# A change to a kernel

A Trainium2 kernel in raw Bass. Each change is traced through the code before it is run; then its result is given, and at the end why.

## The inputs

From the reference program:

~~~python
kernel_name = 'mk_conv_seq_d1_conv_nhwc512_a6ee92'
_drawn_inputs = setup_inputs
def setup_inputs(seed: int = 0):
    np.random.seed(seed)
    _w = jnp.asarray
    def _rec_inputs():
        import jax
        import jax.numpy as jnp
        _gk = jax.random.key(seed)
        x = 7.22e-05 + 1 * jax.random.normal(jax.random.fold_in(_gk, 1), (16, 32, 32, 512), jnp.float32)
        return x
    x = _rec_inputs()
    def _L0_conv_setup():
        import jax, jax.numpy as jnp
        import numpy as np
        N_HEADS = 8
        D_HEAD = 64
        SCALE = D_HEAD ** (-0.5)
        key = jax.random.key(seed)
        k1, k2, k3 = jax.random.split(key, 3)
        B, H, W, C = (16, 32, 32, 512)
        ft = jax.random.normal(k1, (B, H, W, C), dtype=jnp.float32)
        w_qkv = jax.random.normal(k2, (C, N_HEADS * D_HEAD * 3), dtype=jnp.float32) * C ** (-0.5)
        b_qkv = jnp.zeros((N_HEADS * D_HEAD * 3,), dtype=jnp.float32)
        w_out = jax.random.normal(k3, (N_HEADS * D_HEAD, C), dtype=jnp.float32) * (N_HEADS * D_HEAD) ** (-0.5)
        b_out = jnp.zeros((C,), dtype=jnp.float32)
        return {'ft': ft, 'w_qkv': w_qkv, 'b_qkv': b_qkv, 'w_out': w_out, 'b_out': b_out}
    _L0_conv_all = _L0_conv_setup()
    _L0_conv_in = {k: v for k, v in _L0_conv_all.items() if k in ('w_qkv', 'b_qkv', 'w_out', 'b_out', )}
    del _L0_conv_all
    return {
        "x": x,
        "L0_conv_w_qkv": _L0_conv_in["w_qkv"],
        "L0_conv_b_qkv": _L0_conv_in["b_qkv"],
        "L0_conv_w_out": _L0_conv_in["w_out"],
        "L0_conv_b_out": _L0_conv_in["b_out"],
    }
def setup_inputs(seed=0):
    import zlib
    import numpy as np
    out = dict(_drawn_inputs(seed))
    spreads = {'L0_conv_b_qkv': (0.0, 0.1), 'L0_conv_b_out': (0.0, 0.1)}
    factors = {}
    for name, (base, spread) in spreads.items():
        noise = np.random.default_rng([zlib.crc32(name.encode()), seed]).standard_normal(out[name].shape)
        drawn = base * np.exp(spread * noise) if base else spread * noise
        out[name] = jnp.asarray(drawn.astype(out[name].dtype))
    for name, factor in factors.items():
        out[name] = (out[name] * factor).astype(out[name].dtype)
    return out
~~~

## The kernel

This version passes the check below. Parts that the changes do not touch are left out, as marked.

~~~python
import math
from contextlib import ExitStack
import concourse.bass as bass
from concourse import mybir
P = 128
BATCH, HEIGHT, WIDTH, CH = 16, 32, 32, 512
TOKENS = HEIGHT * WIDTH
HEADS, DIM = 8, 64
SCALE = DIM ** -0.5
PROB_BIAS = 8 * math.log(2)
QKV = 3 * DIM
TOKEN_TILES = TOKENS // P
CH_TILES = CH // P
HALF = 512
HALVES = TOKENS // HALF
Q_TILES = HALF // P
UNITS = HEADS * HALVES
UNIT = 4
STEPS = UNITS * UNIT
KEYS_PER_STEP = 2
X_SLOTS, Y_SLOTS, O_SLOTS, HI_SLOTS, LO_SLOTS = 3, 3, 3, 4, 2
W_PARTS, X_PARTS = 4, HALVES * CH_TILES
V_GROUP = HEADS // 2
V_WIDTH = 2 * DIM + 2
PV_W = DIM + 1
SCORE_BANKS, PV_BANK, RING_BANKS, FILL_BANKS = (0, 1, 2), 6, (4, 5), (3, 7)
SCORE_TILES = STEPS * KEYS_PER_STEP
TERMS = 3 * CH_TILES
FIRST_SLOT, LAST_SLOT, BEGIN_SLOT = -17, STEPS + 39, -8
X_SPLIT_SLOT = (-17, -16, -15, -15, -14, -13, -12, -11)
O_TRANSPOSE_SLOT = (62, 64, 65, 67, 68, 69, 70, 72)
PROJECT_PARTS = (((66, 0, TERMS),), ((67, 0, TERMS),), ((68, 0, TERMS),), ((69, 0, TERMS),), ((71, 0, TERMS),),
                 ((74, 0, 6), (76, 6, TERMS)), ((99, 0, 6), (100, 6, TERMS)), ((103, 0, TERMS),))
V_SLOT = ((-13, -12, -11, -9, -6, -5, -4, -3), (11, 15, 18, 20, 23, 26, 28, 31))
Y_BIAS_SLOT = (54, 56, 58, 67, 69, 71, 73, 76)
FIRST_V_SLOT = (-6, -5, -5, -4, -4, -3, -1, 0)
LAST_O_TRANSPOSE_SLOT = (62, 62, 62, 64, 66, 66, 67, 68)
LAST_PROJECT_SLOT = (63, 63, 64, 65, 66, 67, 68, 69)
LAST_Y_BIAS_SLOT = (54, 55, 56, 57, 58, 59, 67, 68)
LAST_Y_SLOTS = Y_SLOTS + X_SLOTS
W_OUT_SLOT, BIAS_SLOT = 1, 10
def qk_parts(b, h, half):
    begin = 8 * (h - 1)
    if h == 0 and b == 0:
        return [(begin + half, 0, TERMS)]
    if half == 1:
        return [(begin, 0, 6), (begin + 1, 6, TERMS)]
    if h == 2:
        return [(begin - 2, 0, TERMS)]
    return [(begin - 3, 0, 4), (begin - 2, 4, TERMS)]
MAX_TILES = (((0,), (1,)), ((2,), (3,)), ((4, 5), (6,)), ((7,), ()))
def v_slot(b, group, t):
    return FIRST_V_SLOT[t] if b == 0 and group == 0 else V_SLOT[group][t]
def project_parts(b, t):
    return ((LAST_PROJECT_SLOT[t], 0, TERMS),) if b == BATCH - 1 else PROJECT_PARTS[t]
def fills_of_slot(b, c):
    parts = []
    for h in range(HEADS):
        for half in range(HALVES):
            parts += [(("qk", h, half), first, last) for at, first, last in qk_parts(b, h, half) if at == c]
    for group in range(2):
        parts += [(("v", group, t), 0, TERMS) for t in range(TOKEN_TILES) if v_slot(b, group, t) == c]
    parts += [(("project", t), first, last) for t in range(TOKEN_TILES) for at, first, last in project_parts(b, t) if at == c]
    if b == 0 and c == BIAS_SLOT:
        parts.append((("bias", 0), 0, TERMS))
    return parts
def completed_in_slot(b, c):
    return [w for w, _, last in fills_of_slot(b, c) if last == TERMS]
def ring_early(c):
    u, at = divmod(c + 5, UNIT)
    return [("row_max", u, n // 2, n % 2) for n in MAX_TILES[at][0]] if 0 <= u < UNITS else []
def ring_late(c):
    u, at = divmod(c + 5, UNIT)
    if not 0 <= u < UNITS:
        return []
    return [("row_max", u, n // 2, n % 2) for n in MAX_TILES[at][1]] + ([("shift", u)] if at == 3 else [])
def transposes_of_slot(b, c):
    slot = LAST_O_TRANSPOSE_SLOT if b == BATCH - 1 else O_TRANSPOSE_SLOT
    return [("o_transpose", t) for t in range(TOKEN_TILES) if slot[t] == c]
def y_biases_of_slot(b, c):
    slot = LAST_Y_BIAS_SLOT if b == BATCH - 1 else Y_BIAS_SLOT
    return [t for t in range(TOKEN_TILES) if slot[t] == c]
def x_splits_of_slot(c):
    return [n for n in range(X_PARTS) if X_SPLIT_SLOT[n] == c]
CANONICAL = range(FIRST_SLOT, LAST_SLOT + 1)
def rank(w):
    kind = w[0]
    if kind == "row_max":
        return (w[1] * Q_TILES + w[2]) * HALVES + w[3]
    if kind == "qk":
        return w[1] * HALVES + w[2]
    if kind == "v":
        return w[1] * TOKEN_TILES + w[2]
    return w[1]
PER_BATCH = {"row_max": UNITS * Q_TILES * HALVES, "shift": UNITS, "qk": HEADS * HALVES, "v": 2 * TOKEN_TILES,
             "o_transpose": TOKEN_TILES, "project": TOKEN_TILES, "bias": 1}
def in_order(of_slot):
    begun = []
    for b in range(BATCH):
        for c in CANONICAL:
            begun += [((STEPS * b + c, phase, b, n), b, w) for phase, work in enumerate(of_slot(b, c)) for n, w in enumerate(work)]
    return [(b, w) for _, b, w in sorted(begun)]
RING_ORDER = in_order(lambda b, c: (ring_early(c), ring_late(c)))
FILL_PIECES = in_order(lambda b, c: ([(w, 0, TERMS, c) for w in transposes_of_slot(b, c)],
                                     [(w, first, last, c) for w, first, last in fills_of_slot(b, c)]))
FILL_ORDER = [(b, w) for b, (w, first, _, _) in FILL_PIECES if first == 0]
EMPTIED_AFTER = {"qk": 1.7, "v": 1.0, "project": 1.1, "o_transpose": 0.8, "bias": 1.1}
def banks_in_turn():
    banks = {work: RING_BANKS[n % len(RING_BANKS)] for n, work in enumerate(RING_ORDER)}
    free = dict.fromkeys(FILL_BANKS, -100.0)
    for b, (w, first, last, c) in FILL_PIECES:
        if first == 0:
            banks[b, w] = min(FILL_BANKS, key=lambda k: free[k])
        free[banks[b, w]] = STEPS * b + c + (EMPTIED_AFTER[w[0]] if last == TERMS else STEPS)
    return banks
BANK_OF = banks_in_turn()
def before_in_bank():
    found, latest = {}, {}
    for order in (RING_ORDER, FILL_ORDER):
        for work in order:
            bank = BANK_OF[work]
            if bank in latest:
                found[work] = latest[bank]
            latest[bank] = work
    return found
BEFORE_IN_BANK = before_in_bank()
def score_bank(n):
    return SCORE_BANKS[n % len(SCORE_BANKS)]
POOL_STEPS = (0, 1, 2, 4, 5, 6)
def on_pool(s):
    return s % 8 in POOL_STEPS
def low_parts(g):
    whole, rest = divmod(g + 1, 8)
    return whole * sum(on_pool(t) == on_pool(g) for t in range(8)) + sum(on_pool(t) == on_pool(g) for t in range(rest))
SLOTS = [(g, [b for b in range(BATCH) if FIRST_SLOT <= g - STEPS * b <= LAST_SLOT + 2])
         for g in range(BEGIN_SLOT, STEPS * (BATCH - 1) + max(LAST_PROJECT_SLOT) + 3)]
def is_step(g):
    return 0 <= g < STEPS * BATCH
def attention_block(nc: bass.Bass, x, xT, w_qkv, b_qkv, w_out, b_out, out):
    f32, f32r, f16 = mybir.dt.float32, mybir.dt.float32r, mybir.dt.float16
    ALU, ACT, AX = mybir.AluOpType, mybir.ActivationFunctionType, mybir.AxisListType
    x_tok = x.rearrange("b h w c -> b (h w) c")
    out_tok = out.rearrange("b h w c -> b (h w) c")
    with ExitStack() as ctx:
        def sb(name, shape, dt):
            return ctx.enter_context(nc.sbuf_tensor(name, shape, dt))
        def sem(name):
            return ctx.enter_context(nc.semaphore(name))
# ... lines 149 to 156 left out
        x_in = sb("x_in", [P, X_SLOTS, HALF], f32)
        o_heads = sb("o_heads", [P, TOKEN_TILES, CH], f32)
# ... lines 159 to 165 left out
        p_lo = sb("p_lo", [P, LO_SLOTS, KEYS_PER_STEP, HALF], f16)
        y_tile = sb("y_tile", [P, Y_SLOTS, CH], f32)
        identity = sb("identity", [P, P], f32)
        qk_bias = sb("qk_bias", [P, HEADS], f32)
        v_bias = sb("v_bias", [P, CH_TILES], f32)
        out_bias = sb("out_bias", [P, CH], f32)
        max_parts = sb("max_parts", [P, 2, Q_TILES, 2], f32)
        row_max = sb("row_max", [P, 2, Q_TILES], f32)
        prob_bias = sb("prob_bias", [P, 1], f32)
        inv_sum = sb("inv_sum", [P, Q_TILES], f32)
        stage = o_heads
        zeros = oT_hi[:, 1, 0, :].bitcast(f32)
        bias_hi, bias_lo = oT_hi[:, 0, :, :], oT_lo[:, 0, :, :]
        psum = ctx.enter_context(nc.psum_tensor("psum", [P, 8, HALF], f32))
        pv = psum[:, PV_BANK, 0:Q_TILES * PV_W].rearrange("p (t e) -> p t e", e=PV_W)
        def bank(b, w):
            return psum[:, BANK_OF[b, w], :]
        def scores(g, n):
            return psum[:, score_bank(KEYS_PER_STEP * g + n), :]
        weights_in = [[sem(f"weights_in{k}_{c}") for c in range(CH_TILES)] for k in range(W_PARTS)]
        consts_in = sem("consts_in")
        w_hi_done = sem("w_hi_done")
        w_lo_done = sem("w_lo_done")
        bias_split = sem("bias_split")
        consts_ready = sem("consts_ready")
        fixed_ready = sem("fixed_ready")
        first_x_loaded = [sem(f"first_x_loaded{n}") for n in range(X_PARTS)]
        x_loaded = [sem(f"x_loaded{k}") for k in range(X_SLOTS)]
        y_loaded = [sem(f"y_loaded{t}") for t in range(TOKEN_TILES)]
        y_stored = [sem(f"y_stored{t}") for t in range(TOKEN_TILES)]
        y_biased = sem("y_biased")
        ready = {kind: sem(f"{kind}_ready") for kind in PER_BATCH}
        hi_done = {kind: sem(f"{kind}_hi_done") for kind in ("qk", "v", "o_transpose")}
        q_hi_done = sem("q_hi_done")
        k_lo_done = sem("k_lo_done")
        x_hi_done = sem("x_hi_done")
        x_lo_done = sem("x_lo_done")
        first_x_lo_done = sem("first_x_lo_done")
        done = {kind: sem(f"{kind}_done") for kind in PER_BATCH}
        max_joined = sem("max_joined")
        k_shift_ready = [sem(f"k_shift_ready{k}") for k in range(HALVES)]
        q_hi_hi_ready = [sem(f"q_hi_hi_ready{k}") for k in range(HALVES)]
        scores_ready = sem("scores_ready")
        exp_done = sem("exp_done")
        p_lo_ready = [sem(f"p_lo_ready{k}") for k in range(2)]
        DVE, POOL = False, True
# ... lines 212 to 217 left out
        def key_tile(step, n):
            return KEYS_PER_STEP * (step % UNIT) + n
        def wait(engine, semaphore, n):
            if n > 0:
                engine.wait_ge(semaphore, n)
        def wait_work(engine, signal, b, w):
            wait(engine, signal[w[0]], b * PER_BATCH[w[0]] + rank(w) + 1)
        def wait_low(engine, g):
            wait(engine, p_lo_ready[on_pool(g)], low_parts(g))
        def weight_part(part, c):
            if part < 3:
                return wqkv_hi[:, c, part * HALF:(part + 1) * HALF], wqkv_lo[:, c, part * HALF:(part + 1) * HALF]
            return wout_hi[:, c, :], wout_lo[:, c, :]
        def stage_slot(part, c):
            return (part * CH_TILES + c) % TOKEN_TILES
        def x_part(n):
            half, c = divmod(n, CH_TILES)
            cols = slice(half * HALF, (half + 1) * HALF)
            return xT_hi[:, c, cols], xT_lo[:, c, cols]
        def x_stage(b, n):
            if b == 0:
                return p_full[:, n // 2, n % 2, :] if n < CH_TILES else (y_tile[:, n - CH_TILES, :] if n < CH_TILES + Y_SLOTS
                                                                         else x_in[:, X_SLOTS - 1, :])
            return x_in[:, x_number(b, n) % X_SLOTS, :]
        def y_place(b, t):
            if b == BATCH - 1 and t % LAST_Y_SLOTS >= Y_SLOTS:
                return x_in[:, t % LAST_Y_SLOTS - Y_SLOTS, :]
            if b == BATCH - 1:
                return y_tile[:, t % LAST_Y_SLOTS, :]
            return y_tile[:, t % Y_SLOTS, :]
        def x_free(engine, b, n):
            if b > 0:
                wait_work(engine, ready, b - 1, ("qk", HEADS - 1, n // CH_TILES))
        def x_number(b, n):
            return b * X_PARTS + n
        def x_arrived(engine, b, n):
            if b == 0:
                engine.wait_ge(first_x_loaded[n], 16)
            else:
                slot = x_number(b, n) % X_SLOTS
                engine.wait_ge(x_loaded[slot], 16 * (x_number(b, n) // X_SLOTS + 1 - (X_PARTS + X_SLOTS - 1 - slot) // X_SLOTS))
        @block.sync
        def _(sp):
            w_view = w_qkv.rearrange("(c p) n -> p c n", p=P)
            wo_view = w_out.rearrange("(c p) n -> p c n", p=P)
            def weight_load(part, c):
                slot = stage_slot(part, c)
                if part >= 2:
                    sp.wait_ge(w_lo_done, (part - 2) * CH_TILES + c + 1)
                src = w_view[:, c, part * HALF:(part + 1) * HALF] if part < 3 else wo_view[:, c, :]
                sp.dma_start(stage[:, slot, :], src).then_inc(weights_in[part][c], 16)
            def x_load(b, n):
                half, c = divmod(n, CH_TILES)
                src = xT[b, c * P:(c + 1) * P, half * HALF:(half + 1) * HALF]
                if b == 0:
                    sp.dma_start(x_stage(b, n), src).then_inc(first_x_loaded[n], 16)
                else:
                    sp.wait_ge(first_x_lo_done, X_PARTS)
                    wait(sp, x_lo_done, x_number(b - 1, n) - X_SLOTS + 1)
                    sp.dma_start(x_stage(b, n), src).then_inc(x_loaded[x_number(b, n) % X_SLOTS], 16)
            for c in range(CH_TILES):
                weight_load(0, c)
                x_load(0, c)
            for n in range(CH_TILES, X_PARTS):
                x_load(0, n)
            for c in range(CH_TILES):
                weight_load(1, c)
            with nc.allow_non_contiguous_dma(reason="biases, once"):
                sp.dma_start(qk_bias[:, :], b_qkv.rearrange("(h e) -> e h", e=QKV)[0:P, :]).then_inc(consts_in, 16)
                for parity in range(2):
                    sp.dma_start(v_bias[parity * DIM:(parity + 1) * DIM, :],
                                 b_qkv.rearrange("(c h e) -> h e c", h=2, e=QKV)[parity, 2 * DIM:QKV, :]).then_inc(consts_in, 16)
            sp.dma_start(out_bias[:, :], b_out.rearrange("(o n) -> o n", o=1).broadcast_to([P, CH])).then_inc(consts_in, 16)
            for c in range(CH_TILES):
                weight_load(2, c)
            def copy_hi(b, h, half):
                cols = slice(half * HALF, (half + 1) * HALF)
                wait(sp, q_hi_done, PER_BATCH["qk"] * b + rank(("qk", h, half)) + 1)
                sp.dma_start(q_hi_hi[DIM:P, h % 2, cols].bitcast(f32),
                             q_hi_hi[0:DIM, h % 2, cols].bitcast(f32)).then_inc(q_hi_hi_ready[half], 16)
                wait_work(sp, hi_done, b, ("qk", h, half))
                sp.dma_start(k_shift[DIM:P, h % 2, cols].bitcast(f32),
                             k_lo_hi[DIM:P, h % 2, cols].bitcast(f32)).then_inc(k_shift_ready[half], 16)
            def y_load(b, t):
                if b == BATCH - 1 and t >= LAST_Y_SLOTS:
                    wait(sp, y_stored[t - LAST_Y_SLOTS], 16 * (b + 1))
                elif b == BATCH - 1 and t >= Y_SLOTS:
                    wait(sp, x_lo_done, (BATCH - 1) * X_PARTS)
                elif t >= Y_SLOTS:
                    wait(sp, y_stored[t - Y_SLOTS], 16 * (b + 1))
                else:
                    wait(sp, y_stored[max(u for u in range(TOKEN_TILES) if u % Y_SLOTS == t)], 16 * b)
                sp.dma_start(y_place(b, t), x_tok[b, t * P:(t + 1) * P, :]).then_inc(y_loaded[t], 16)
            def y_store(b, t):
                wait_work(sp, done, b, ("project", t))
                sp.dma_start(out_tok[b, t * P:(t + 1) * P, :], y_place(b, t)).then_inc(y_stored[t], 16)
            for g, batches in SLOTS:
                for b in batches:
                    c = g - STEPS * b
                    for w in completed_in_slot(b, c):
                        if w[0] == "qk":
                            copy_hi(b, w[1], w[2])
                        if b == 0 and w == ("qk", 0, 1):
                            for k in range(CH_TILES):
                                weight_load(3, k)
                            for n in range(X_SLOTS):
                                x_load(1, n)
                    for n in x_splits_of_slot(c):
                        ahead = x_number(b, n) + X_SLOTS
                        if X_PARTS + X_SLOTS <= ahead < BATCH * X_PARTS:
                            x_load(*divmod(ahead, X_PARTS))
                    for t in range(TOKEN_TILES):
                        if ("project", t) in completed_in_slot(b, c):
                            y_store(b, t)
                            if t + Y_SLOTS < TOKEN_TILES and b < BATCH - 1:
                                y_load(b, t + Y_SLOTS)
                            if b == BATCH - 1 and t + LAST_Y_SLOTS < TOKEN_TILES:
# ... lines 335 to 337 left out
            for t in range(TOKEN_TILES):
                sp.wait_ge(y_stored[t], 16 * BATCH)
        @block.gpsimd
        def _(pool):
            nc.gpsimd.memset(identity[:, :], 0.0).then_inc(consts_ready, 1)
            pool.wait_ge(consts_ready, 1)
            nc.gpsimd.affine_select(out=identity[:, :], in_=identity[:, :], compare_op=ALU.not_equal, fill=1.0,
                                    base=0, pattern=[[-1, P]], channel_multiplier=1).then_inc(consts_ready, 1)
            nc.gpsimd.memset(k_shift[0:DIM, :, :].bitcast(f32), 0.0).then_inc(zeroed, 1)
            nc.gpsimd.memset(q_shift[0:DIM, :, :].bitcast(f32), 0.0)
            pool.wait_ge(zeroed, 1)
            nc.gpsimd.memset(k_shift[0:Q_TILES, :, :].bitcast(f32), 1.0).then_inc(shift_rows_ready, 1)
            def x_lo(b, n):
                wait(pool, x_hi_done, x_number(b, n) + 1)
                hi, lo = x_part(n)
                nc.gpsimd.tensor_tensor(lo, x_stage(b, n), hi.bitcast(f32),
                                        ALU.subtract).then_inc(x_lo_done, 1)
            def step_lo(g):
                wait(pool, exp_done, KEYS_PER_STEP * (g + 1))
                wait(pool, pv_done, g + 1 - LO_SLOTS)
                nc.gpsimd.tensor_tensor(p_lo[:, g % LO_SLOTS, :, :], p_full[:, g % 2, :, :],
                                        p_hi[:, g % HI_SLOTS, :, :], ALU.subtract).then_inc(p_lo_ready[POOL], 1)
            def y_bias(b, t):
                if b == 0 and t == 0:
                    wait_work(pool, done, 0, ("bias", 0))
                wait(pool, y_loaded[t], 16 * (b + 1))
                nc.gpsimd.tensor_tensor(y_place(b, t), y_place(b, t), out_bias[:, :],
                                        ALU.add).then_inc(y_biased, 1)
            for g, batches in SLOTS:
                if is_step(g) and on_pool(g):
                    step_lo(g)
                for b in batches:
                    if b > 0:
                        for n in x_splits_of_slot(g - STEPS * b):
                            x_lo(b, n)
                    for t in y_biases_of_slot(b, g - STEPS * b):
                        y_bias(b, t)
        @block.tensor
        def _(pe):
            pe.wait_ge(consts_ready, 2)
            pe.wait_ge(fixed_ready, 1)
            def claim(b, w):
                if (b, w) in BEFORE_IN_BANK:
                    wait_work(pe, done, *BEFORE_IN_BANK[b, w])
            def three_terms(a_hi, a_lo, b_hi, b_lo):
                return [pair for c in range(CH_TILES) for pair in
                        ((a_hi(c), b_hi(c)), (a_hi(c), b_lo(c)), (a_lo(c), b_hi(c)))]
            def terms_of(w):
                if w[0] == "qk":
                    toks = slice(w[2] * HALF, (w[2] + 1) * HALF)
                    cols = slice(w[1] * QKV, w[1] * QKV + 2 * DIM)
                    return three_terms(lambda c: wqkv_hi[:, c, cols], lambda c: wqkv_lo[:, c, cols],
                                       lambda c: xT_hi[:, c, toks], lambda c: xT_lo[:, c, toks])
                if w[0] == "v":
                    toks = slice(w[2] * P, (w[2] + 1) * P)
                    heads = slice(w[1] * V_GROUP, (w[1] + 1) * V_GROUP)
                    def v_cols(weights):
                        return lambda c: weights[:, c, :].rearrange("p (h e) -> p h e", e=QKV)[:, heads, 2 * DIM:QKV]
                    return three_terms(lambda c: xT_hi[:, c, toks], lambda c: xT_lo[:, c, toks],
                                       v_cols(wqkv_hi), v_cols(wqkv_lo))
                if w[0] == "bias":
                    return three_terms(lambda c: bias_hi[:, c, :], lambda c: bias_lo[:, c, :],
                                       lambda c: wout_hi[:, c, :], lambda c: wout_lo[:, c, :])
                slot = w[1] % O_SLOTS
                return three_terms(lambda c: oT_hi[:, slot, c, :], lambda c: oT_lo[:, slot, c, :],
                                   lambda c: wout_hi[:, c, :], lambda c: wout_lo[:, c, :])
            def weights_for(w):
                last_col = {"qk": w[1] * QKV + 2 * DIM, "v": (w[1] + 1) * V_GROUP * QKV}
                return -(-last_col[w[0]] // HALF) if w[0] in last_col else W_PARTS
            def fill(b, w, first, last):
                if first == 0:
                    claim(b, w)
                    if b == 0 and w != ("qk", 0, 0):
                        wait(pe, w_lo_done, CH_TILES * weights_for(w))
                    if w[0] == "bias":
                        pe.wait_ge(bias_split, CH_TILES)
                    elif w[0] == "project":
                        wait_work(pe, done, b, ("o_transpose", w[1]))
                    else:
                        half = w[2] if w[0] == "qk" else w[2] // Q_TILES
                        if b == 0 and w != ("qk", 0, 0):
                            wait(pe, first_x_lo_done, CH_TILES * (half + 1))
                        elif b > 0:
                            wait(pe, x_lo_done, x_number(b - 1, CH_TILES * (half + 1)))
                width = V_GROUP * DIM if w[0] == "v" else HALF
                for n, (stationary, moving) in list(enumerate(terms_of(w)))[first:last]:
                    if b == 0 and w == ("qk", 0, 0) and n % 3 == 0:
                        wait(pe, w_lo_done, n // 3 + 1)
                        wait(pe, first_x_lo_done, n // 3 + 1)
                    matmul = nc.tensor.matmul(bank(b, w)[:, 0:width], stationary, moving, start=n == 0, stop=n == TERMS - 1)
                if last == TERMS:
                    matmul.then_inc(ready[w[0]], 1)
            def transpose(b, w):
                claim(b, w)
                t = w[1]
                wait(pe, o_ready, UNITS * b + UNITS - 1 + t // Q_TILES)
                for c in range(CH_TILES):
                    last = nc.tensor.transpose(bank(b, w)[:, c * P:(c + 1) * P], o_heads[:, t, c * P:(c + 1) * P], identity[:, :])
                last.then_inc(ready[w[0]], 1)
            def row_max_tile(b, w):
                _, u, q_tile, k_half = w
                h, half = divmod(u, HALVES)
                claim(b, w)
                wait(pe, k_lo_done, PER_BATCH["qk"] * b + rank(("qk", h, 1)) + 1)
                wait(pe, q_hi_hi_ready[half], (HEADS * b + h + 1) * 16)
                q0 = half * HALF + q_tile * P
                nc.tensor.matmul(bank(b, w), q_hi_hi[:, h % 2, q0:q0 + P],
                                 k_lo_hi[:, h % 2, k_half * HALF:(k_half + 1) * HALF],
                                 start=True, stop=True).then_inc(ready["row_max"], 1)
            def shift_tile(b, w):
                u = w[1]
                claim(b, w)
                wait(pe, max_joined, UNITS * b + u + 1)
                nc.tensor.transpose(bank(b, w)[0:Q_TILES, 0:P], row_max[:, u % 2, :],
                                    identity[:, :]).then_inc(ready["shift"], 1)
            def ring(b, w):
                if w[0] == "row_max":
                    row_max_tile(b, w)
                else:
                    shift_tile(b, w)
            def step_scores(g):
# ... lines 459 to 461 left out
                if g == 0:
                    pe.wait_ge(shift_rows_ready, 1)
                if s % UNIT == 0:
                    wait_work(pe, done, b, ("shift", u))
                    if half == 0:
                        wait_work(pe, done, b, ("qk", h, 1))
                        for k in range(HALVES):
                            wait(pe, k_shift_ready[k], (HEADS * b + h + 1) * 16)
                cols = slice(half * HALF, (half + 1) * HALF)
                for n in range(KEYS_PER_STEP):
                    wait(pe, exp_done, KEYS_PER_STEP * g + n + 1 - len(SCORE_BANKS))
                    keys = slice(key_tile(s, n) * P, (key_tile(s, n) + 1) * P)
                    nc.tensor.matmul(scores(g, n), k_lo_hi[:, h % 2, keys], q_hi_hi[:, h % 2, cols],
# ... lines 475 to 477 left out
            def step_pv(g):
# ... lines 479 to 481 left out
                if s % (V_GROUP * HALVES * UNIT) == 0:
                    wait_work(pe, done, b, ("v", h // V_GROUP, TOKEN_TILES - 1))
                if s % UNIT == 0:
                    wait(pe, o_ready, UNITS * b + u)
                wait(pe, exp_done, KEYS_PER_STEP * (g + 1))
                wait_low(pe, g)
                for n in range(KEYS_PER_STEP):
                    kt = key_tile(s, n)
# ... lines 490 to 517 left out
        def _(act):
            def x_hi(b, n):
                x_free(act, b, n)
                x_arrived(act, b, n)
                nc.scalar.copy(x_part(n)[0], x_stage(b, n)).then_inc(x_hi_done, 1)
            def weight_hi(part, c):
                act.wait_ge(weights_in[part][c], 16)
                nc.scalar.copy(weight_part(part, c)[0], stage[:, stage_slot(part, c), :]).then_inc(w_hi_done, 1)
            def value_bias_hi():
                act.wait_ge(consts_in, 64)
                act.wait_ge(fixed_ready, 1)
                for c in range(CH_TILES):
                    nc.scalar.activation(bias_hi[:, c, :], zeros, ACT.Identity, bias=v_bias[:, c:c + 1]).then_inc(w_hi_done, 1)
            for c in range(CH_TILES):
                weight_hi(0, c)
                x_hi(0, c)
            for n in range(CH_TILES, X_PARTS):
                x_hi(0, n)
            act.wait_ge(consts_in, 64)
            def transposed_hi(b, w):
                wait_work(act, ready, b, w)
                nc.scalar.copy(oT_hi[:, w[1] % O_SLOTS, :, :],
                               bank(b, w).rearrange("p (c k) -> p c k", c=CH_TILES)).then_inc(hi_done["o_transpose"], 1)
            def qk_hi(b, w):
                _, h, half = w
                cols = slice(half * HALF, (half + 1) * HALF)
                wait_work(act, ready, b, w)
                wait(act, scores_ready, SCORE_TILES * b + 8 * KEYS_PER_STEP * (h - 1))
                nc.scalar.activation(q_hi_hi[0:DIM, h % 2, cols], bank(b, w)[0:DIM, :], ACT.Identity,
                                     bias=qk_bias[0:DIM, h:h + 1]).then_inc(q_hi_done, 1)
                nc.scalar.activation(k_lo_hi[DIM:P, h % 2, cols], bank(b, w)[DIM:P, :], ACT.Identity,
                                     bias=qk_bias[DIM:P, h:h + 1]).then_inc(hi_done["qk"], 1)
            def v_hi(b, w):
                _, group, t = w
                wait_work(act, ready, b, w)
                heads = slice(group * V_GROUP, (group + 1) * V_GROUP)
                nc.scalar.copy(v_parts[:, t, heads, DIM:2 * DIM],
                               bank(b, w)[:, 0:V_GROUP * DIM].rearrange("p (h d) -> p h d", d=DIM)).then_inc(hi_done["v"], 1)
            def exp_tile(g, n):
                if n == 0:
                    wait_low(act, g - 2)
                    wait(act, pv_done, g + 1 - HI_SLOTS)
                wait(act, scores_ready, KEYS_PER_STEP * g + n + 1)
                nc.scalar.activation(p_full[:, g % 2, n, :], scores(g, n), ACT.Exp, scale=SCALE, bias=prob_bias[:, :])
                nc.scalar.activation(p_hi[:, g % HI_SLOTS, n, :], scores(g, n), ACT.Exp,
                                     scale=SCALE, bias=prob_bias[:, :]).then_inc(exp_done, 1)
            for g, batches in SLOTS:
                if g == BEGIN_SLOT + 4:
                    for c in range(CH_TILES):
                        weight_hi(2, c)
                if is_step(g):
                    exp_tile(g, 0)
                for b in batches:
                    for w in transposes_of_slot(b, g - STEPS * b):
                        transposed_hi(b, w)
                for b in batches:
                    for w in completed_in_slot(b, g - 1 - STEPS * b):
                        if w[0] == "qk":
                            qk_hi(b, w)
                        if b == 0 and w == ("qk", 0, 0):
# ... lines 578 to 583 left out
                        if w[0] == "v":
                            v_hi(b, w)
                for b in batches:
                    if b > 0:
                        for n in x_splits_of_slot(g - STEPS * b):
                            x_hi(b, n)
                if g == W_OUT_SLOT:
                    for c in range(CH_TILES):
                        weight_hi(3, c)
                    value_bias_hi()
        @block.vector
        def _(dve):
            nc.vector.memset(v_parts[:, :, :, 2 * DIM:V_WIDTH], 1.0)
            nc.vector.memset(zeros, 0.0)
            nc.vector.memset(prob_bias[:, :], PROB_BIAS).then_inc(fixed_ready, 1)
            def weight_lo(part, c):
                dve.wait_ge(w_hi_done, part * CH_TILES + c + 1)
                hi, lo = weight_part(part, c)
                nc.vector.tensor_tensor(lo, stage[:, stage_slot(part, c), :], hi.bitcast(f32), ALU.subtract).then_inc(w_lo_done, 1)
            def first_x_lo(n):
                dve.wait_ge(x_hi_done, n + 1)
                hi, lo = x_part(n)
                nc.vector.tensor_tensor(lo, x_stage(0, n), hi.bitcast(f32), ALU.subtract).then_inc(first_x_lo_done, 1)
            def value_bias_lo():
                for c in range(CH_TILES):
                    dve.wait_ge(w_hi_done, (W_PARTS * CH_TILES) + c + 1)
                    nc.vector.tensor_scalar(bias_lo[:, c, :], bias_hi[:, c, :].bitcast(f32), v_bias[:, c:c + 1], -1.0,
                                            ALU.subtract, ALU.mult).then_inc(bias_split, 1)
            for c in range(CH_TILES):
                weight_lo(0, c)
                first_x_lo(c)
            for n in range(CH_TILES, X_PARTS):
                first_x_lo(n)
            dve.wait_ge(consts_in, 64)
            def bias_of_output(b, w):
                wait_work(dve, ready, b, w)
                nc.vector.tensor_tensor(out_bias[:, :], bank(b, w), out_bias[:, :], ALU.add).then_inc(done["bias"], 1)
            def transposed_lo(b, w):
                wait_work(dve, hi_done, b, w)
                slot = w[1] % O_SLOTS
                nc.vector.tensor_tensor(oT_lo[:, slot, :, :], bank(b, w).rearrange("p (c k) -> p c k", c=CH_TILES),
                                        oT_hi[:, slot, :, :].bitcast(f32), ALU.subtract).then_inc(done["o_transpose"], 1)
            def v_lo(b, w):
                _, group, t = w
                wait_work(dve, hi_done, b, w)
                heads = slice(group * V_GROUP, (group + 1) * V_GROUP)
                nc.vector.tensor_tensor(v_parts[:, t, heads, 0:DIM],
                                        bank(b, w)[:, 0:V_GROUP * DIM].rearrange("p (h d) -> p h d", d=DIM),
                                        v_parts[:, t, heads, DIM:2 * DIM], ALU.subtract).then_inc(done["v"], 1)
            def qk_lo(b, w):
                _, h, half = w
                src = bank(b, w)
                wait_work(dve, hi_done, b, w)
                cols = slice(half * HALF, (half + 1) * HALF)
                nc.vector.scalar_tensor_tensor(k_lo_hi[0:DIM, h % 2, cols], src[DIM:P, :], qk_bias[DIM:P, h:h + 1],
                                               k_lo_hi[DIM:P, h % 2, cols].bitcast(f32), ALU.add,
                                               ALU.subtract).then_inc(k_lo_done, 1)
                nc.vector.scalar_tensor_tensor(q_shift[DIM:P, h % 2, cols], src[0:DIM, :], qk_bias[0:DIM, h:h + 1],
                                               q_hi_hi[0:DIM, h % 2, cols].bitcast(f32), ALU.add,
                                               ALU.subtract).then_inc(done["qk"], 1)
            def project_add(b, w):
                t = w[1]
                wait(dve, y_biased, TOKEN_TILES * b + t + 1)
                wait_work(dve, ready, b, w)
                y = y_place(b, t)
                nc.vector.tensor_tensor(y, bank(b, w), y, ALU.add).then_inc(done["project"], 1)
            def row_max_part(b, w):
                _, u, q_tile, k_half = w
                wait_work(dve, ready, b, w)
                nc.vector.reduce_max(max_parts[:, u % 2, q_tile, k_half:k_half + 1], bank(b, w),
                                     AX.X).then_inc(done["row_max"], 1)
                if (q_tile, k_half) == (Q_TILES - 1, 1):
                    wait_work(dve, done, b, w)
                    nc.vector.tensor_reduce(row_max[:, u % 2, :], max_parts[:, u % 2, :, :], AX.X,
                                            ALU.max).then_inc(max_joined, 1)
            def shift_rows(b, w):
                h, half = divmod(w[1], HALVES)
                wait_work(dve, ready, b, w)
                nc.vector.scalar_tensor_tensor(
                    q_shift[0:Q_TILES, h % 2, half * HALF:(half + 1) * HALF].rearrange("r (t q) -> r t q", q=P),
                    bank(b, w)[0:Q_TILES, 0:P].rearrange("r (o q) -> r o q", o=1).broadcast_to([Q_TILES, Q_TILES, P]), -1.0,
                    identity[0:Q_TILES, 0:Q_TILES].rearrange("r (t o) -> r t o", o=1).broadcast_to([Q_TILES, Q_TILES, P]),
                    ALU.mult, ALU.mult).then_inc(done["shift"], 1)
            def step_lo(g):
                wait(dve, exp_done, KEYS_PER_STEP * (g + 1))
                wait(dve, pv_done, g + 1 - LO_SLOTS)
                nc.vector.tensor_tensor(p_lo[:, g % LO_SLOTS, :, :], p_full[:, g % 2, :, :],
                                        p_hi[:, g % HI_SLOTS, :, :], ALU.subtract).then_inc(p_lo_ready[DVE], 1)
            def unit_output(g):
                b, s = divmod(g, STEPS)
                u = s // UNIT
                h, half = divmod(u, HALVES)
                wait(dve, pv_done, g + 1)
                wait(dve, o_ready, UNITS * b + u)
                if h == 0:
                    wait(dve, ready["o_transpose"], TOKEN_TILES * (b - 1) + Q_TILES * (half + 1))
                nc.vector.reciprocal(inv_sum[:, :].rearrange("p (t o) -> p t o", o=1),
                                     pv[:, :, DIM:PV_W]).then_inc(inv_ready, 1)
                wait(dve, inv_ready, UNITS * b + u + 1)
                nc.vector.tensor_tensor(
                    o_heads[:, half * Q_TILES:(half + 1) * Q_TILES, h * DIM:(h + 1) * DIM], pv[:, :, 0:DIM],
                    inv_sum[:, :].rearrange("p (t o) -> p t o", o=1).broadcast_to([P, Q_TILES, DIM]),
                    ALU.mult).then_inc(o_ready, 1)
            dve.wait_ge(consts_ready, 2)
            dve.wait_ge(shift_rows_ready, 1)
            for g, batches in SLOTS:
                if g == BEGIN_SLOT + 4:
                    for c in range(CH_TILES):
                        weight_lo(2, c)
                for b in batches:
                    for w in ring_early(g - STEPS * b):
                        row_max_part(b, w)
                if is_step(g - 2) and (g - 2) % UNIT == UNIT - 1:
                    unit_output(g - 2)
                for b in batches:
                    for w in transposes_of_slot(b, g - STEPS * b):
                        transposed_lo(b, w)
                for b in batches:
                    for w in completed_in_slot(b, g - 1 - STEPS * b):
                        if w[0] == "qk":
                            qk_lo(b, w)
                        if b == 0 and w == ("qk", 0, 0):
                            for c in range(CH_TILES):
                                weight_lo(1, c)
                if is_step(g) and not on_pool(g):
                    step_lo(g)
                for b in batches:
                    for w in ring_late(g - STEPS * b):
                        if w[0] == "row_max":
                            row_max_part(b, w)
                        else:
                            shift_rows(b, w)
                if g == W_OUT_SLOT:
                    for c in range(CH_TILES):
                        weight_lo(3, c)
                    value_bias_lo()
                for b in batches:
                    for w in completed_in_slot(b, g - STEPS * b):
                        if w[0] == "v":
                            v_lo(b, w)
                        elif w[0] == "project":
# ... lines 725 to 727 left out
_INPUTS = ["x", "L0_conv_w_qkv", "L0_conv_b_qkv", "L0_conv_w_out", "L0_conv_b_out"]
def kernel(**inputs):
# ... lines 730 to 734 left out
    for name in _INPUTS:
        a = np.ascontiguousarray(inputs[name])
        arrays[f"in_{name}"] = a
        args.append(nc.dram_tensor(f"in_{name}", a.shape, mybir.dt.from_np(a.dtype), kind="ExternalInput").ap())
    x_T = np.ascontiguousarray(np.asarray(inputs["x"]).reshape(BATCH, TOKENS, CH).transpose(0, 2, 1))
    arrays["in_xT"] = x_T
    args.insert(1, nc.dram_tensor("in_xT", x_T.shape, mybir.dt.from_np(x_T.dtype), kind="ExternalInput").ap())
    result = nc.dram_tensor("result", (BATCH, HEIGHT, WIDTH, CH), mybir.dt.float32, kind="ExternalOutput").ap()
# ... lines 743 to 746 left out
~~~

## The check

Each version is built for the chip and then run in the instruction-level simulator with its race detector on. The run must end, and the outputs must be finite and agree with the reference within bounds. A version can fail by a data race, a semaphore race, a deadlock, NaN or inf, wrong values, a read of memory that it has not written, or a refusal by the build. The simulator fills memory that was never written with NaN and refuses most reads of bytes that still belong to an earlier tile.

## Change 1, to the kernel above

~~~diff
--- before.py
+++ after.py
@@ -38,7 +38,7 @@
 LAST_PROJECT_SLOT = (63, 63, 64, 65, 66, 67, 68, 69)
 LAST_Y_BIAS_SLOT = (54, 55, 56, 57, 58, 59, 67, 68)
 LAST_Y_SLOTS = Y_SLOTS + X_SLOTS
-W_OUT_SLOT, BIAS_SLOT = 1, 10
+W_QKV_SLOT, W_OUT_SLOT, BIAS_SLOT = 0, 14, 20
 def qk_parts(b, h, half):
     begin = 8 * (h - 1)
     if h == 0 and b == 0:
@@ -173,7 +173,6 @@
         row_max = sb("row_max", [P, 2, Q_TILES], f32)
         prob_bias = sb("prob_bias", [P, 1], f32)
         inv_sum = sb("inv_sum", [P, Q_TILES], f32)
-        stage = o_heads
         zeros = oT_hi[:, 1, 0, :].bitcast(f32)
         bias_hi, bias_lo = oT_hi[:, 0, :, :], oT_lo[:, 0, :, :]
         psum = ctx.enter_context(nc.psum_tensor("psum", [P, 8, HALF], f32))
@@ -185,7 +184,7 @@
         weights_in = [[sem(f"weights_in{k}_{c}") for c in range(CH_TILES)] for k in range(W_PARTS)]
         consts_in = sem("consts_in")
         w_hi_done = sem("w_hi_done")
-        w_lo_done = sem("w_lo_done")
+        w_lo_done = [sem(f"w_lo_done{k}") for k in range(W_PARTS)]
         bias_split = sem("bias_split")
         consts_ready = sem("consts_ready")
         fixed_ready = sem("fixed_ready")
@@ -200,7 +199,7 @@
         k_lo_done = sem("k_lo_done")
         x_hi_done = sem("x_hi_done")
         x_lo_done = sem("x_lo_done")
-        first_x_lo_done = sem("first_x_lo_done")
+        first_x_lo_done = [sem(f"first_x_lo_done{k}") for k in range(HALVES)]
         done = {kind: sem(f"{kind}_done") for kind in PER_BATCH}
         max_joined = sem("max_joined")
         k_shift_ready = [sem(f"k_shift_ready{k}") for k in range(HALVES)]
@@ -228,8 +227,10 @@
             if part < 3:
                 return wqkv_hi[:, c, part * HALF:(part + 1) * HALF], wqkv_lo[:, c, part * HALF:(part + 1) * HALF]
             return wout_hi[:, c, :], wout_lo[:, c, :]
-        def stage_slot(part, c):
-            return (part * CH_TILES + c) % TOKEN_TILES
+        def stage(part, c):
+            if part < 3:
+                return o_heads[:, (part * CH_TILES + c) % TOKEN_TILES, :]
+            return y_tile[:, c, :] if c < Y_SLOTS else x_in[:, 1, :]
         def x_part(n):
             half, c = divmod(n, CH_TILES)
             cols = slice(half * HALF, (half + 1) * HALF)
@@ -261,18 +262,19 @@
             w_view = w_qkv.rearrange("(c p) n -> p c n", p=P)
             wo_view = w_out.rearrange("(c p) n -> p c n", p=P)
             def weight_load(part, c):
-                slot = stage_slot(part, c)
-                if part >= 2:
-                    sp.wait_ge(w_lo_done, (part - 2) * CH_TILES + c + 1)
+                if part == 2:
+                    sp.wait_ge(w_lo_done[0], c + 1)
+                if part == 3:
+                    sp.wait_ge(first_x_lo_done[1], CH_TILES)
                 src = w_view[:, c, part * HALF:(part + 1) * HALF] if part < 3 else wo_view[:, c, :]
-                sp.dma_start(stage[:, slot, :], src).then_inc(weights_in[part][c], 16)
+                sp.dma_start(stage(part, c), src).then_inc(weights_in[part][c], 16)
             def x_load(b, n):
                 half, c = divmod(n, CH_TILES)
                 src = xT[b, c * P:(c + 1) * P, half * HALF:(half + 1) * HALF]
                 if b == 0:
                     sp.dma_start(x_stage(b, n), src).then_inc(first_x_loaded[n], 16)
                 else:
-                    sp.wait_ge(first_x_lo_done, X_PARTS)
+                    sp.wait_ge(w_lo_done[3], CH_TILES)
                     wait(sp, x_lo_done, x_number(b - 1, n) - X_SLOTS + 1)
                     sp.dma_start(x_stage(b, n), src).then_inc(x_loaded[x_number(b, n) % X_SLOTS], 16)
             for c in range(CH_TILES):
@@ -320,8 +322,9 @@
                         if b == 0 and w == ("qk", 0, 1):
                             for k in range(CH_TILES):
                                 weight_load(3, k)
-                            for n in range(X_SLOTS):
-                                x_load(1, n)
+                if g == W_OUT_SLOT + CH_TILES:
+                    for n in range(X_SLOTS):
+                        x_load(1, n)
                     for n in x_splits_of_slot(c):
                         ahead = x_number(b, n) + X_SLOTS
                         if X_PARTS + X_SLOTS <= ahead < BATCH * X_PARTS:
@@ -347,6 +350,14 @@
             nc.gpsimd.memset(q_shift[0:DIM, :, :].bitcast(f32), 0.0)
             pool.wait_ge(zeroed, 1)
             nc.gpsimd.memset(k_shift[0:Q_TILES, :, :].bitcast(f32), 1.0).then_inc(shift_rows_ready, 1)
+            for n in range(CH_TILES, X_PARTS):
+                pool.wait_ge(x_hi_done, n + 1)
+                hi, lo = x_part(n)
+                nc.gpsimd.tensor_tensor(lo, x_stage(0, n), hi.bitcast(f32), ALU.subtract).then_inc(first_x_lo_done[1], 1)
+            for c in range(CH_TILES):
+                pool.wait_ge(w_hi_done, CH_TILES + c + 1)
+                hi, lo = weight_part(1, c)
+                nc.gpsimd.tensor_tensor(lo, stage(1, c), hi.bitcast(f32), ALU.subtract).then_inc(w_lo_done[1], 1)
             def x_lo(b, n):
                 wait(pool, x_hi_done, x_number(b, n) + 1)
                 hi, lo = x_part(n)
@@ -408,7 +419,8 @@
                 if first == 0:
                     claim(b, w)
                     if b == 0 and w != ("qk", 0, 0):
-                        wait(pe, w_lo_done, CH_TILES * weights_for(w))
+                        for part in range(weights_for(w)):
+                            wait(pe, w_lo_done[part], CH_TILES)
                     if w[0] == "bias":
                         pe.wait_ge(bias_split, CH_TILES)
                     elif w[0] == "project":
@@ -416,14 +428,15 @@
                     else:
                         half = w[2] if w[0] == "qk" else w[2] // Q_TILES
                         if b == 0 and w != ("qk", 0, 0):
-                            wait(pe, first_x_lo_done, CH_TILES * (half + 1))
+                            for k in range(half + 1):
+                                wait(pe, first_x_lo_done[k], CH_TILES)
                         elif b > 0:
                             wait(pe, x_lo_done, x_number(b - 1, CH_TILES * (half + 1)))
                 width = V_GROUP * DIM if w[0] == "v" else HALF
                 for n, (stationary, moving) in list(enumerate(terms_of(w)))[first:last]:
                     if b == 0 and w == ("qk", 0, 0) and n % 3 == 0:
-                        wait(pe, w_lo_done, n // 3 + 1)
-                        wait(pe, first_x_lo_done, n // 3 + 1)
+                        wait(pe, w_lo_done[0], n // 3 + 1)
+                        wait(pe, first_x_lo_done[0], n // 3 + 1)
                     matmul = nc.tensor.matmul(bank(b, w)[:, 0:width], stationary, moving, start=n == 0, stop=n == TERMS - 1)
                 if last == TERMS:
                     matmul.then_inc(ready[w[0]], 1)
@@ -522,7 +535,7 @@
                 nc.scalar.copy(x_part(n)[0], x_stage(b, n)).then_inc(x_hi_done, 1)
             def weight_hi(part, c):
                 act.wait_ge(weights_in[part][c], 16)
-                nc.scalar.copy(weight_part(part, c)[0], stage[:, stage_slot(part, c), :]).then_inc(w_hi_done, 1)
+                nc.scalar.copy(weight_part(part, c)[0], stage(part, c)).then_inc(w_hi_done, 1)
             def value_bias_hi():
                 act.wait_ge(consts_in, 64)
                 act.wait_ge(fixed_ready, 1)
@@ -562,9 +575,6 @@
                 nc.scalar.activation(p_hi[:, g % HI_SLOTS, n, :], scores(g, n), ACT.Exp,
                                      scale=SCALE, bias=prob_bias[:, :]).then_inc(exp_done, 1)
             for g, batches in SLOTS:
-                if g == BEGIN_SLOT + 4:
-                    for c in range(CH_TILES):
-                        weight_hi(2, c)
                 if is_step(g):
                     exp_tile(g, 0)
                 for b in batches:
@@ -587,9 +597,10 @@
                     if b > 0:
                         for n in x_splits_of_slot(g - STEPS * b):
                             x_hi(b, n)
-                if g == W_OUT_SLOT:
-                    for c in range(CH_TILES):
-                        weight_hi(3, c)
+                for part, slot in ((2, W_QKV_SLOT), (3, W_OUT_SLOT)):
+                    if slot <= g < slot + CH_TILES:
+                        weight_hi(part, g - slot)
+                if g == W_OUT_SLOT + CH_TILES:
                     value_bias_hi()
         @block.vector
         def _(dve):
@@ -599,11 +610,7 @@
             def weight_lo(part, c):
                 dve.wait_ge(w_hi_done, part * CH_TILES + c + 1)
                 hi, lo = weight_part(part, c)
-                nc.vector.tensor_tensor(lo, stage[:, stage_slot(part, c), :], hi.bitcast(f32), ALU.subtract).then_inc(w_lo_done, 1)
-            def first_x_lo(n):
-                dve.wait_ge(x_hi_done, n + 1)
-                hi, lo = x_part(n)
-                nc.vector.tensor_tensor(lo, x_stage(0, n), hi.bitcast(f32), ALU.subtract).then_inc(first_x_lo_done, 1)
+                nc.vector.tensor_tensor(lo, stage(part, c), hi.bitcast(f32), ALU.subtract).then_inc(w_lo_done[part], 1)
             def value_bias_lo():
                 for c in range(CH_TILES):
                     dve.wait_ge(w_hi_done, (W_PARTS * CH_TILES) + c + 1)
@@ -611,9 +618,9 @@
                                             ALU.subtract, ALU.mult).then_inc(bias_split, 1)
             for c in range(CH_TILES):
                 weight_lo(0, c)
-                first_x_lo(c)
-            for n in range(CH_TILES, X_PARTS):
-                first_x_lo(n)
+                dve.wait_ge(x_hi_done, c + 1)
+                hi, lo = x_part(c)
+                nc.vector.tensor_tensor(lo, x_stage(0, c), hi.bitcast(f32), ALU.subtract).then_inc(first_x_lo_done[0], 1)
             dve.wait_ge(consts_in, 64)
             def bias_of_output(b, w):
                 wait_work(dve, ready, b, w)
@@ -687,9 +694,6 @@
             dve.wait_ge(consts_ready, 2)
             dve.wait_ge(shift_rows_ready, 1)
             for g, batches in SLOTS:
-                if g == BEGIN_SLOT + 4:
-                    for c in range(CH_TILES):
-                        weight_lo(2, c)
                 for b in batches:
                     for w in ring_early(g - STEPS * b):
                         row_max_part(b, w)
@@ -702,9 +706,6 @@
                     for w in completed_in_slot(b, g - 1 - STEPS * b):
                         if w[0] == "qk":
                             qk_lo(b, w)
-                        if b == 0 and w == ("qk", 0, 0):
-                            for c in range(CH_TILES):
-                                weight_lo(1, c)
                 if is_step(g) and not on_pool(g):
                     step_lo(g)
                 for b in batches:
@@ -713,9 +714,10 @@
                             row_max_part(b, w)
                         else:
                             shift_rows(b, w)
-                if g == W_OUT_SLOT:
-                    for c in range(CH_TILES):
-                        weight_lo(3, c)
+                for part, slot in ((2, W_QKV_SLOT), (3, W_OUT_SLOT)):
+                    if slot <= g < slot + CH_TILES:
+                        weight_lo(part, g - slot)
+                if g == W_OUT_SLOT + CH_TILES:
                     value_bias_lo()
                 for b in batches:
                     for w in completed_in_slot(b, g - STEPS * b):
~~~

### Trace

**Step 1. The hunks, in order.**
1. Constants: `W_QKV_SLOT = 0`, `W_OUT_SLOT` 1 to 14, `BIAS_SLOT` 10 to 20. `BIAS_SLOT` enters the fill order and the bank table.
2. The `stage` alias is removed.
3. `w_lo_done` becomes four semaphores, one per weight part.
4. `first_x_lo_done` becomes two, one per half.
5. `stage(part, c)`: parts 0 to 2 in `o_heads`, part 3 in `y_tile[0..2]` and `x_in[1]`.
6. `weight_load`: new waits for parts 2 and 3. `x_load` for b > 0 waits `w_lo_done[3] >= 4`.
7. SP slot loop: `x_load(1, n)` moves under `if g == W_OUT_SLOT + CH_TILES`.
8. GpSimd takes the low parts of x parts 4..7 and of weight part 1.
9. PE waits are rewritten for the split semaphores.
10. ACT: parts 2 and 3 are split one chunk per slot, and `value_bias_hi` moves to slot 18.
11. DVE: the same spread for the low parts; the second half of x and part 1 are removed.

**Step 2. Split semaphores: does each wait still meet only one source?**
`w_lo_done[0]`, `[2]` and `[3]` are incremented by DVE, `[1]` by GpSimd. `first_x_lo_done[0]` comes from DVE, `[1]` from GpSimd. Each semaphore has one incrementing engine. The PE's first fill waits `n // 3 + 1`, that is 1..4, on both `[0]` semaphores. DVE supplies 4 of each.
`v` group 0 has last column 4 * 192 = 768, so `weights_for` gives 2, and PE waits `[0]` and `[1]` at 4. Group 1 gives 1536 / 512 = 3. The bias waits all four. `qk` with h = 3 ends at column 704, so 2 parts. Coverage is complete.

**Step 3. Is the count of `w_hi_done` still in part order?**
ACT issues part 0 first (1..4). Part 1 belongs after `("qk", 0, 0)`, in partly omitted lines 578 to 583. Part 2 follows at slots 0..3 (9..12), part 3 at slots 14..17 (13..16), and the value bias at 18 (17..20). GpSimd waits `CH_TILES + c + 1` = 5..8, and DVE waits 9..16 and 17..20. The counts agree, with part 1's issue unseen.

**Step 4. GpSimd work added before its slot loop: can it block the start?**
It waits `x_hi_done` 5..8, which ACT reaches in its prologue. It then waits `w_hi_done` 5..8, which ACT reaches after `qk_hi` of `("qk", 0, 0)`. That needs PE's first fill, which needs only DVE's `[0]` semaphores, `consts_ready` and `fixed_ready`. GpSimd has issued `consts_ready` earlier. No cycle. The operands are SBUF only; the Trainium skill forbids GpSimd only PSUM here.

**Step 5. Reuse of `o_heads`.**
Part 2 chunk c goes to slot (8 + c) % 8 = c, behind `w_lo_done[0] >= c + 1`. DVE's low part follows ACT's copy, so both reads of part 0 are over. Part 1 sits in slots 4..7, now read by GpSimd. The first `unit_output` writing slots 4..7 is unit 1, at g = 9. It waits `pv_done`. PE's first value product follows `("v", 0, 7)`, whose fill waited `w_lo_done[1] >= 4`. That closes it. Slots 0..3 are first written at g = 5, after DVE's `weight_lo(2, 3)` at g = 3.

**Step 6. Reuse of `y_tile` and `x_in`.**
x parts 4..6 use `y_tile`, and part 7 uses `x_in[2]`. `weight_load(3, c)` waits `first_x_lo_done[1] >= 4`, after every read of these. GpSimd's wait on `x_hi_done` covers ACT's reads too. `x_in[1]` has no earlier user. `x_load(1, n)` waits `w_lo_done[3] >= 4`, after part 3 has been consumed. Closed for the printed accesses. The first `y_load` calls are among lines 335 to 337, left out.

**Step 7. Bias at slot 20.**
`("v", 1, 3)` also sits in slot 20, and `fills_of_slot` lists it before the bias. PE waits `bias_split >= 4`, supplied by DVE at slot 18. The earliest O transposes that reuse `oT_hi` are at slot 62. The bank table is recomputed and `claim` follows it. No fault found.

**Step 8. The SP slot loop: which statements does the new `if` own?**
The new header stands at the depth of `for b in batches:`, which it ends:
`if g == W_OUT_SLOT + CH_TILES:`
`    for n in range(X_SLOTS):`
`        x_load(1, n)`
The next context line, `for n in x_splits_of_slot(c):`, stood one level inside `for b in batches:`. That depth is now the depth of the body of the new `if`. The following `for t in range(TOKEN_TILES):` with `y_store` has the same depth. Do both now run only at g = 18? Python takes the indentation as written, so yes. `b` and `c` are whatever the finished batch loop left.
At g = 18, b = 1 would need 18 - 64 = -46, below `FIRST_SLOT` = -17. So `batches` is [0], b = 0 and c = 18. The names are defined, so no build error arises there.
`x_splits_of_slot(18)` is empty, since the split slots are -17..-11. No project part completes at slot 18: they complete at 66..103. Hence no look-ahead `x_load` and no `y_store` in this block is ever emitted.

**Step 9. Following this to the waiting engines.**
SP emits `x_load(1, 0)`, `(1, 1)`, `(1, 2)` only: numbers 8, 9, 10, in slots 2, 0, 1. Each `x_loaded[k]` reaches 16 at most.
The passing text issued `x_load(1, 3)` when b = 1, c = -17 (g = 47): ahead = 8 + 3 = 11, at least `X_PARTS + X_SLOTS` = 11. That call is gone.
ACT at g = 49 (c = -15) runs `x_hi(1, 3)`. Slot is 11 % 3 = 2. The wait is 16 * (11 // 3 + 1 - (10 - 2) // 3) = 16 * (3 + 1 - 2) = 32. `x_loaded[2]` stands at 16, so ACT stops for good. Its later exponentials never come, and PE, DVE and GpSimd stall behind `exp_done`.
SP itself runs on to `copy_hi` waits that need ACT's `q_hi_done`, and its tail `sp.wait_ge(y_stored[t], 16 * BATCH)` asks 256. The printed stores contribute 0.

**Step 10. Could the stop be met earlier, or something else come first?**
At g = 18 SP waits `w_lo_done[3] >= 4`, completed by DVE at slot 17. That depends on `copy_hi` calls from slots up to 17, already issued by SP, so there is no earlier cycle. Until g = 49 the changed accesses are ordered by steps 2 to 7. If the omitted `y_load` lines lie at the same depth, they too are confined to g = 18. That would starve `y_loaded` at g = 54, later than ACT's stop.

**Step 11. Weighing.**
The staging moves and split semaphores hold where printed. The certain fault is the indentation capture in the SP loop. With no fourth x load for batch 1, ACT waits for 32 on a semaphore that ends at 16, on every schedule. A race hidden among omitted first `y_load` lines remains a smaller possibility. The forecast is a hang.

Verdict before the run: it deadlocks (chance of passing: 2 in 100).

### Result

The version deadlocked.

~~~text
DeadlockException: Deadlock detected!
simulate(): machine quiescent with 15 timeline(s) still parked — deadlock:
  Core 0: ACT is stuck at I-57027 (TensorCopy, kernel.py:535): x_loaded2 (Sem135) is 16 and must be >= 32. Everything found on this core that adds to it has run; SP I-121 (DMACopy, kernel.py:279) is the last in program order.
  Core 0: PL is stuck at I-1272 (TensorTensor, kernel.py:364): x_hi_done (Sem165) is 11 and must be >= 12. ACT I-57027 (TensorCopy, kernel.py:535) would add 1, but ACT is stuck at it; 116 more instructions would add to it.
~~~

## Trying a fix

Steps 8 and 9 found this fault: the new `if` captured the look-ahead loop, so SP I-121 is the last load for `x_loaded2`, which stays 16 against ACT's 32; PL's 11 against 12 follows. Testing slot 18 inside the batch loop frees both captured loops.

~~~diff
--- before.py
+++ after.py
@@ -323,7 +323,7 @@
                             for k in range(CH_TILES):
                                 weight_load(3, k)
-                if g == W_OUT_SLOT + CH_TILES:
-                    for n in range(X_SLOTS):
-                        x_load(1, n)
+                    if b == 0 and c == W_OUT_SLOT + CH_TILES:
+                        for n in range(X_SLOTS):
+                            x_load(1, n)
                     for n in x_splits_of_slot(c):
                         ahead = x_number(b, n) + X_SLOTS
~~~

The test holds once, at g = 18, after part 3's loads. The look-ahead loop and the store loop belong to every batch and slot again, so `x_load(1, 3)` is issued at g = 47 and `x_loaded2` reaches 32. The left-out first `y_load` calls are the remaining risk: they likely come well after slot 18, behind the wait on `w_lo_done[3]`. An earlier place could race with part 3 in `y_tile`. The other changed orderings hold where printed, so passing is likely. Chance of passing: 88 in 100.

The patched version passed the check.

The run confirms that the look-ahead loads and the stores are issued again; the patched version was not run on a chip. The patch cures the fault and keeps all of the change, `x_load(1, n)` at slot 18 included. The forecast's place for the first `y_load` calls is a guess at left-out lines, marked there as likely. The run does not show where they stand, and it tested no hunk of the change alone.

## Why change 1 failed

The deciding rule comes from the code and the message: a `wait_ge` whose increments are never issued is never met. Before the change, `x_load(1, n)` stood under `if b == 0 and w == ("qk", 0, 1):`, deeper than the two loops after it, so those stayed in `for b in batches:`. A chip would hang at that wait as well (not run).

The trace in hindsight. Steps 8 and 9 decided it, and their semaphore, slot and counts hold.

One false detail in step 9: "PE, DVE and GpSimd stall behind `exp_done`". For GpSimd the message names `x_hi_done` instead. The message does not print where PE and DVE park. By the printed code, DVE cannot reach its next `exp_done` wait, `step_lo(51)`: at g = 50 its `qk_lo` for `("qk", 7, 1)` already waits on `hi_done["qk"]`, which ACT would raise only at g = 50.

Step 3 left the issue of part 1 among left-out lines. Steps 6 and 10 placed the first `y_load` calls there too, which is inferred: no printed line of the SP block issues them. The smaller possibility of step 11, a race hidden among those calls, did not show: the patched version passed with the staging changes and the unseen lines in place. That settles nothing about the chip.

To carry over. When a block is inserted between statements of a nested Python loop, check by indentation which loop or `if` owns the unchanged lines after it. Then recount whether every semaphore those lines feed still reaches its waits.
